# A change to a kernel

A Trainium2 kernel in Tile for eight cores. Each change is traced through the code before it is run; then its result is given, and at the end why.

## The inputs

From the reference program:

~~~python
kernel_name = 'mk_macaron_d1_jaxref_r4_af1aa5'
~~~

The reference program's inputs, by name, type and shape, before any split over the cores:

~~~text
L0_attn_x: bfloat16 [16, 1024, 256]
L0_attn_norm_w: bfloat16 [256]
L0_attn_w_in: bfloat16 [256, 1024]
L0_attn_conv_w: bfloat16 [512, 1, 4]
L0_attn_conv_b: bfloat16 [512]
L0_attn_w_x: bfloat16 [512, 48]
L0_attn_w_dt: bfloat16 [16, 512]
L0_attn_b_dt: bfloat16 [512]
L0_attn_A_log: bfloat16 [512, 16]
L0_attn_D: bfloat16 [512]
L0_attn_w_out: bfloat16 [512, 256]
L0_ffn_w_gate: bfloat16 [704, 256]
L0_ffn_w_up: bfloat16 [704, 256]
L0_ffn_w_down: bfloat16 [256, 704]
~~~

## The kernel

This version passes the check below.

~~~python
from concourse import bass, mybir
F32 = mybir.dt.float32
BF = mybir.dt.bfloat16
U16 = mybir.dt.uint16
I16 = mybir.dt.int16
F16 = mybir.dt.float16
RND = 1.5 * 2.0**32
A = mybir.AluOpType
AF = mybir.ActivationFunctionType
X = mybir.AxisListType.X
G = 4
AHEAD = 1500
EVERY = 2
CM = (1, 1, 1, 1, 1, 1, 1, 0)
CHUNKS = ((0, 0, 512), (1, 0, 512), (0, 512, 512), (1, 512, 512))
DM = 256
DI = 512
NS = 16
FI = 704
RMS_EPS = 1.1920928955078125e-07
def input_shard_spec():
    return {"L0_attn_x": (("core_a", "core_b", "hbm"), None, None)}
def kernel(tc, ins, outs):
    nc = tc.nc
    v, g_, s, pe = nc.vector, nc.gpsimd, nc.scalar, nc.tensor
    x_in = ins["L0_attn_x"]
    out = outs[0]
    import contextlib
    with contextlib.ExitStack() as st:
        cp = st.enter_context(tc.tile_pool(name="const", bufs=1))
        wp = st.enter_context(tc.tile_pool(name="work", bufs=2))
        ps = st.enter_context(tc.psum_pool(name="ps", bufs=2))
        dr = st.enter_context(tc.tile_pool(name="dr", bufs=2, space=bass.MemoryType.DRAM))
        ident = cp.tile([128, 128], BF, name="ident")
        v.memset(ident[:], 1.0)
        g_.affine_select(out=ident[:], in_=ident[:], compare_op=A.is_equal, fill=0.0, base=0, pattern=[[-1, 128]], channel_multiplier=1)
        ident2 = cp.tile([128, 128], BF, name="ident2")
        v.tensor_scalar(ident2[:], ident[:], 2.0, None, A.mult)
        mhalf = cp.tile([128, 2, G], F32, name="mhalf")
        v.memset(mhalf[:], -0.5)
        def quant(src, shape3, tag, bufs, ttag=None, stag=None, floor=1e-12, scale_eng=None, norm_eng=None):
            gg, J, B = shape3
            xn = wp.tile([128, gg, J, B], BF, name="xn", tag=tag, bufs=bufs)
            v.tensor_scalar(xn[:].bitcast(U16), src.bitcast(U16), 0x7FFF, None, A.bitwise_and)
            m8 = wp.tile([128, gg, J // 2, B], BF, name="m8", tag=ttag or tag + "t", bufs=4 if ttag else 2)
            v.tensor_tensor(m8[:], xn[:, :, 0:8, :], xn[:, :, 8:16, :], A.max)
            v.tensor_tensor(m8[:, :, 0:4, :], m8[:, :, 0:4, :], m8[:, :, 4:8, :], A.max)
            v.tensor_tensor(m8[:, :, 0:2, :], m8[:, :, 0:2, :], m8[:, :, 2:4, :], A.max)
            sc = wp.tile([128, 3, gg, B], BF, name="sc", tag=stag or tag + "s", bufs=2)
            v.tensor_tensor(sc[:, 0], m8[:, :, 0, :], m8[:, :, 1, :], A.max)
            v.tensor_scalar(sc[:, 1], sc[:, 0], 2.0**14 / 6.0, floor * 2.0**14, A.mult, A.max)
            with nc.allow_low_precision(reason="bf16 scale"):
                v.reciprocal(sc[:, 2], sc[:, 1])
            def bc(t):
                return t.unsqueeze(2).broadcast_to([128, gg, J, B])
            (norm_eng or v).tensor_tensor(xn[:].bitcast(F16), src, bc(sc[:, 2]), A.mult)
            v.tensor_scalar(xn[:].bitcast(I16), xn[:].bitcast(I16), RND, -RND, A.add, A.add)
            (scale_eng or v).tensor_tensor(xn[:], xn[:].bitcast(F16), bc(sc[:, 1]), A.mult)
            return xn
        wgu = cp.tile([128, 2, 2, 16, 44], BF, name="wgu")
        wd = cp.tile([128, 6, 256], BF, name="wd")
        def to_jb(wj, wr, engs):
            for i, e in enumerate(engs):
                o, r_ = wj[:, i, :, :], wr[:, i, :].rearrange("p (b j) -> p j b", j=16)
                (s.copy if e is s else e.tensor_copy)(o, r_)
        raws = {}
        def ffn_load():
            for w, key in enumerate(("L0_ffn_w_gate", "L0_ffn_w_up")):
                wr = wp.tile([128, 6, 256], BF, name="wr", tag="g", bufs=2)
                nc.sync.dma_start(out=wr[:, 0:5, :], in_=ins[key][0:640, :].rearrange("(i p) k -> p i k", p=128))
                nc.sync.dma_start(out=wr[0:64, 5, :], in_=ins[key][640:704, :])
                v.memset(wr[64:128, 5, :], 0.0)
                raws[w] = wr
            wr = wp.tile([128, 2, FI], BF, name="wr2", tag="hb", bufs=2)
            nc.sync.dma_start(out=wr[:], in_=ins["L0_ffn_w_down"][:, :].rearrange("(i p) k -> p i k", p=128))
            raws[2] = wr
        def up_weights(w, engs):
            wj = wp.tile([128, 6, 16, 16], BF, name="wj", tag="ht", bufs=3)
            to_jb(wj, raws[w], engs)
            q = quant(wj[:], (6, 16, 16), "cr", 4, "dg", "qhs")
            qf = q[:].rearrange("p i j b -> p i (j b)")
            for kt in range(2):
                pt = ps.tile([128, 704], BF, name="pt", tag="mm", bufs=2)
                for i in range(6):
                    r = 128 if i < 5 else 64
                    pe.transpose(pt[:, i * 128:i * 128 + r], qf[0:r, i, kt * 128:(kt + 1) * 128], ident[0:r, 0:r])
                s.copy(wgu[:, kt, w].rearrange("k j b -> k b j"), pt[:].rearrange("k (b j) -> k b j", j=16))
        def down_weights():
            wj = wp.tile([128, 2, 16, 44], BF, name="wj2", tag="ht", bufs=3)
            to_jb(wj, raws[2], (s, g_))
            q = quant(wj[:], (2, 16, 44), "cr", 4, "dg", "qhs")
            qf = q[:].rearrange("p i j b -> p i (j b)")
            for i in range(2):
                pt = ps.tile([128, 6, 128], BF, name="pt", tag="bv", bufs=2)
                for f in range(6):
                    r = 128 if f < 5 else 64
                    pe.transpose(pt[0:r, f, :], qf[:, i, f * 128:f * 128 + r], ident[:])
                s.copy(wd[:, 0:5, i * 128:(i + 1) * 128], pt[:, 0:5, :])
                s.copy(wd[0:64, 5, i * 128:(i + 1) * 128], pt[0:64, 5, :])
        state = cp.tile([128, 2, 4, 16], F32, name="state")
        def stats(xt, G, rms=False):
            bs = wp.tile([128, 4, 6], F32, name="bs", tag="bs", bufs=2)
            mv = wp.tile([128, 4, 2], F32, name="mv", tag="mv", bufs=2)
            for g in range(G):
                v.bn_stats(bs[:, g, :], xt[:, g, :])
            for g in range(G):
                v.bn_aggr(mv[:, g, :], bs[:, g, :])
            R = 2 if rms else 1
            rs = wp.tile([128, 2, 4], F32, name="rs", tag="rs", bufs=3)
            nm = wp.tile([128, 2, 4], F32, name="nm", tag="nm", bufs=3)
            for r in range(R):
                v.tensor_scalar(nm[:, r, 0:G], mv[:, 0:G, 0], -1.0, None, A.mult)
            v.tensor_scalar(rs[:, 0, 0:G], mv[:, 0:G, 1], 1e-5, None, A.add)
            if rms:
                v.tensor_scalar(rs[:, 1, 0:G], mv[:, 0:G, 1], 1.0 + RMS_EPS, 1e-5 * RMS_EPS, A.mult, A.add)
            g_.tensor_tensor(rs[:, 0:R, 0:G], rs[:, 0:R, 0:G], mhalf[:, 0:R, 0:G], A.pow)
            g_.tensor_tensor(nm[:, 0:R, 0:G], nm[:, 0:R, 0:G], rs[:, 0:R, 0:G], A.mult)
            return rs, nm
        def stats_act(xt, G, junk, rms=False, sums=None):
            if sums is None:
                sums = wp.tile([128, 4], F32, name="sums", tag="sums", bufs=3)
                for g in range(G):
                    s.activation(junk[:, g], xt[:, g, :], AF.Identity, accum_out=sums[:, g:g + 1])
            R = 2 if rms else 1
            nm = wp.tile([128, 2, 4], F32, name="nm", tag="nm", bufs=3)
            for r in range(R):
                g_.tensor_scalar(nm[:, r, 0:G], sums[:, 0:G], -1.0 / 256, None, A.mult)
            yield
            var = wp.tile([128, 4], F32, name="var", tag="sums", bufs=3)
            for g in range(G):
                s.activation(junk[:, g], xt[:, g, :], AF.Square, bias=nm[:, 0, g:g + 1], accum_out=var[:, g:g + 1])
            rs = wp.tile([128, 2, 4], F32, name="rs", tag="rs", bufs=3)
            g_.tensor_scalar(rs[:, 0, 0:G], var[:, 0:G], 1.0 / 256, 1e-5, A.mult, A.add)
            if rms:
                g_.tensor_scalar(rs[:, 1, 0:G], var[:, 0:G], (1.0 + RMS_EPS) / 256, 1e-5 * RMS_EPS, A.mult, A.add)
            g_.tensor_tensor(rs[:, 0:R, 0:G], rs[:, 0:R, 0:G], mhalf[:, 0:R, 0:G], A.pow)
            g_.tensor_tensor(nm[:, 0:R, 0:G], nm[:, 0:R, 0:G], rs[:, 0:R, 0:G], A.mult)
            return rs, nm
        def ffn_in(xt, G, alone):
            xl = wp.tile([128, G, 16, 16], BF, name="xl", tag="xl", bufs=2)
            if alone:
                rs, nm = stats(xt, G)
            else:
                rs, nm = yield from stats_act(xt, G, xl[:].rearrange("p g j b -> p g (j b)"))
            yield
            for g in range(G):
                s.activation(xl[:, g].rearrange("p j b -> p b j"), xt[:, g, :].rearrange("p (b j) -> p b j", j=16), AF.Identity, bias=nm[:, 0, g:g + 1], scale=rs[:, 0, g:g + 1])
            yield
            xq = quant(xl[:], (G, 16, 16), "qx", 2)
            xqf = xq[:].rearrange("p g j b -> p g (j b)")
            yield
            pt = ps.tile([128, 2, G, 128], BF, name="ptx", tag="tr", bufs=1)
            for k in range(2):
                for g in range(G):
                    pe.transpose(pt[:, k, g, :], xqf[:, g, k * 128:(k + 1) * 128], ident[:])
            xqT = wp.tile([128, 2, G, 128], BF, name="xqT", tag="xqT", bufs=2)
            s.copy(xqT[:], pt[:])
            return xqT
        group_end = []
        def together(acts, first, last):
            if group_end:
                tc.add_manual_dep(first.ins, group_end[-1].ins.name, mybir.DependencyInfo(mybir.DependencyClass.NoSync, mybir.DependencyReason.DATA), reason="groups")
            group_end.append(last)
            for i in acts:
                tc.add_manual_dep(i.ins, last.ins.name, mybir.DependencyInfo(mybir.DependencyClass.Sync, mybir.DependencyReason.DATA), reason="together")
        def ffn_up(xqT, G, alone):
            hs, gus = [], []
            for g in range(G):
                if g % 2 == 0:
                    gu = wp.tile([128, 2, 2, 2, 352], BF, name="gu", tag="gu", bufs=2)
                    gus.append(gu)
                    if alone:
                        hs.append(wp.tile([128, 2, 16, 44], BF, name="h", tag="hb", bufs=2))
                for hh in range(2):
                    pp = ps.tile([128, 2, 512], F32, name="pgu", tag="mm", bufs=2)
                    for w in range(2):
                        for k in range(2):
                            pe.matmul(pp[:, w, 0:352], xqT[:, k, g, :], wgu[:, k, w, hh * 8:hh * 8 + 8, :], start=k == 0, stop=k == 1)
                    if alone:
                        s.activation(gu[:, g % 2, 0, hh], pp[:, 0, 0:352], AF.Silu)
                        v.tensor_tensor(hs[-1][:, g % 2, hh * 8:hh * 8 + 8].rearrange("p j b -> p (j b)"), gu[:, g % 2, 0, hh], pp[:, 1, 0:352], A.mult)
                    else:
                        evac = s.copy(gu[:, g % 2, :, hh], pp[:, :, 0:352])
            if not alone:
                gfs = [gu[:].rearrange("p g w hh c -> p g w (hh c)") for gu in gus]
                for gf in gfs:
                    with tc.high_priority(offset=3 * AHEAD):
                        i = s.activation(gf[:, :, 0], gf[:, :, 0], AF.Silu)
                    tc.add_manual_dep(i.ins, evac.ins.name, mybir.DependencyInfo(mybir.DependencyClass.NoSync, mybir.DependencyReason.DATA), reason="one load")
                for gf in gfs:
                    h = wp.tile([128, 2, 16, 44], BF, name="h", tag="hb", bufs=2)
                    v.tensor_tensor(h[:].rearrange("p g j b -> p g (j b)"), gf[:, :, 0], gf[:, :, 1], A.mult)
                    hs.append(h)
            yield
            return hs
        def ffn_down(hs, xt, xo, alone, done=None, sums=None):
            for g2, h in zip(range(0, 2 * len(hs), 2), hs):
                hq = quant(h[:], (2, 16, 44), "qh", 2, scale_eng=v if alone else g_)
                yield
                hqf = hq[:].rearrange("p g j b -> p g (j b)")
                po = ps.tile([128, 2, 256], F32, name="po", tag="y" if alone else "mm", bufs=1 if alone else 2)
                for g in range(2):
                    pt = ps.tile([128, 6, 128], BF, name="pth", tag="bv" if alone else "tr", bufs=2 if alone else 1)
                    for f in range(6):
                        r = 128 if f < 5 else 64
                        pe.transpose(pt[0:r, f, :], hqf[:, g, f * 128:f * 128 + r], ident[:])
                    hT = wp.tile([128, 6, 128], BF, name="hT", tag="hT", bufs=2)
                    cpy = v.tensor_copy if alone and g else s.copy
                    cpy(hT[:, 0:5, :], pt[:, 0:5, :])
                    cpy(hT[0:64, 5, :], pt[0:64, 5, :])
                    for f in range(6):
                        r = 128 if f < 5 else 64
                        pe.matmul(po[:, g, :], hT[0:r, f, :], wd[0:r, f, :], start=f == 0, stop=f == 5 and sums is None)
                    if sums is not None:
                        pe.matmul(po[:, g, :], ident2[:], xt[:, g2 + g, :], start=False, stop=True)
                        s.activation(xo[:, g2 + g, :], po[:, g, :], AF.Identity, scale=0.5, accum_out=sums[:, g2 + g:g2 + g + 1])
                if sums is None:
                    v.scalar_tensor_tensor(xo[:, g2:g2 + 2, :], po[:], 0.5, xt[:, g2:g2 + 2, :], A.mult, A.add)
                if done is not None:
                    done(g2)
                yield
        tails = [cp.tile([128, 2, 3], BF, name=f"tail{i}") for i in range(2)]
        def front(x1, sums, sq, t0, T, first=False):
            G = T // 128
            xn = wp.tile([128, G, 256], BF, name="xnm", tag="xl", bufs=2)
            if sums is None:
                rs, nm = stats(x1, G, rms=True)
            else:
                rs, nm = yield from stats_act(x1, G, xn, True, sums)
            yield
            rs1 = wp.tile([128, 4], F32, name="rs1", tag="rs1", bufs=2)
            g_.tensor_scalar(rs1[:, 0:G], rs[:, 0, 0:G], 1.0, None, A.add)
            base = x1
            for g in range(G):
                s.activation(xn[:, g, :], x1[:, g, :], AF.Identity, bias=nm[:, 1, g:g + 1], scale=rs[:, 1, g:g + 1])
            for g in range(G):
                g_.tensor_scalar(base[:, g, :], x1[:, g, :], rs1[:, g:g + 1], nm[:, 0, g:g + 1], A.mult, A.add)
            yield
            pt = ps.tile([128, 2, G, 128], BF, name="ptn", tag="tr", bufs=1)
            for k in range(2):
                for g in range(G):
                    pe.transpose(pt[:, k, g, :], xn[:, g, k * 128:(k + 1) * 128], ident[:])
            xnT = wp.tile([128, 2, 3 + T], BF, name="xnT", tag="xnT", bufs=2)
            if t0 == 0:
                g_.memset(xnT[:, :, 0:3], 0.0)
            else:
                g_.tensor_copy(xnT[:, :, 0:3], tails[sq][:])
            s.copy(xnT[:, :, 3:3 + T], pt[:].rearrange("p k g t -> p k (g t)"))
            if t0 + T < 1024:
                g_.tensor_copy(tails[sq][:], xnT[:, :, T:T + 3])
            yield
            def z_group():
                acts, mms = [], []
                pzs = []
                for d2 in range(0, 4, 2):
                    pz = ps.tile([128, 2, T], F32, name="pz", tag="mm", bufs=2)
                    for dt in (d2, d2 + 1):
                        for k in range(2):
                            mms.append(pe.matmul(pz[:, dt - d2], wz[:, k, dt * 128:(dt + 1) * 128], xnT[:, k, 3:3 + T], start=k == 0, stop=k == 1))
                    pzs.append(pz)
                for pz in pzs:
                    sz = wp.tile([128, 2, T], BF, name="sz", tag="sz", bufs=4)
                    with tc.high_priority(offset=0 if first else 3 * AHEAD):
                        acts.append(s.activation(sz[:], pz[:], AF.Silu))
                    szs.extend([sz[:, 0], sz[:, 1]])
                if not first:
                    together(acts, mms[0], mms[-1])
            us, szs, acts, mms = [], [], [], []
            pus = []
            for d2 in range(0, 4, 2):
                pu = ps.tile([128, 2, T], F32, name="pcv", tag="mm", bufs=2)
                for dt in (d2, d2 + 1):
                    for k in range(2):
                        for tap in range(4):
                            mm = pe.matmul(pu[:, dt - d2], wcv[:, k, tap, dt * 128:(dt + 1) * 128], xnT[:, k, tap:tap + T], start=(k == 0 and tap == 0), stop=(k == 1 and tap == 3))
                            mms.append(mm)
                    pus.append(pu[:, dt - d2])
            for dt in range(4):
                u = wp.tile([128, T], BF, name="u", tag="u", bufs=8)
                with tc.high_priority(offset=3 * AHEAD):
                    acts.append(s.activation(u[:], pus[dt], AF.Silu, bias=cbf[:, dt:dt + 1]))
                us.append(u)
            if not first:
                together(acts, mms[0], mms[-1])
            yield
            px = ps.tile([48, T], F32, name="px", tag="mm", bufs=2)
            for dt in range(4):
                pe.matmul(px[:], wx[:, dt, :], us[dt][:], start=dt == 0, stop=dt == 3)
            xd = wp.tile([48, T], BF, name="xd", tag="xd", bufs=1)
            s.copy(xd[:], px[:])
            cd = dr.tile([16, T], BF, name="cd", tag="cd", bufs=2)
            nc.sync.dma_start(out=cd[:], in_=xd[32:48, :])
            Cr = []
            for q in range(4):
                cr = wp.tile([128, 4, T], BF, name="cr", tag="cr", bufs=4)
                nc.sync.dma_start(out=cr[:], in_=cd[q * 4:q * 4 + 4, :].unsqueeze(0).broadcast_to([128, 4, T]))
                Cr.append(cr)
            if not first:
                z_group()
            yield
            pb = ps.tile([128, G, 16], F32, name="pb", tag="mm", bufs=2)
            for tt in range(G):
                for dt in range(4):
                    pe.matmul(pb[:, tt, :], us[dt][:, tt * 128:(tt + 1) * 128], wx[:, dt, 16:32], start=dt == 0, stop=dt == 3)
            Bt = wp.tile([128, G, 16], BF, name="Bt", tag="Bt", bufs=2)
            s.copy(Bt[:], pb[:])
            dgs = []
            for q in range(4):
                dg = wp.tile([128, G, 4, 128], BF, name="dg", tag="dg", bufs=4)
                for h in range(0, G, 2):
                    (v if first and q < 2 else g_).tensor_tensor(
                        dg[:, h:h + 2], ident[:].unsqueeze(1).unsqueeze(1).broadcast_to([128, 2, 4, 128]),
                        Bt[:, h:h + 2, q * 4:q * 4 + 4].unsqueeze(3).broadcast_to([128, 2, 4, 128]), A.mult)
                dgs.append(dg)
            dls = []
            vT = wp.tile([128, G, DI], BF, name="vT", tag="vT", bufs=2)
            acts, mms = [], []
            yield
            pds = []
            for d2 in range(0, 4, 2):
                pd = ps.tile([128, 2, T], F32, name="pd", tag="mm", bufs=2)
                for dt in (d2, d2 + 1):
                    mms.append(pe.matmul(pd[:, dt - d2], wdt[:, dt * 128:(dt + 1) * 128], xd[0:16, :], start=True, stop=True))
                    pds.append(pd[:, dt - d2])
            for dt in range(4):
                dl = wp.tile([128, T], F32, name="dl", tag="dl", bufs=8)
                with tc.high_priority(offset=3 * AHEAD):
                    acts.append(s.activation(dl[:], pds[dt], AF.Softplus, bias=b2[:, dt:dt + 1]))
                dls.append(dl)
            if not first:
                together(acts, mms[0], mms[-1])
            for dt in range(4):
                yield
                vv = wp.tile([128, T], BF, name="vv", tag="vv", bufs=2)
                v.tensor_tensor(vv[:], dls[dt][:], us[dt][:], A.mult)
                pv = ps.tile([128, G, 128], BF, name="pv", tag="tr", bufs=1)
                for tt in range(G):
                    pe.transpose(pv[:, tt, :], vv[:, tt * 128:(tt + 1) * 128], ident[:])
                s.copy(vT[:, :, dt * 128:(dt + 1) * 128], pv[:])
            if first:
                z_group()
            return dict(us=us, szs=szs, Cr=Cr, dgs=dgs, dls=dls, vT=vT, base=base)
        cm = [0]
        def scan(f, x2, sq, t0, T):
            G = T // 128
            us, szs, Cr, dgs, dls, vT, base = (f[k] for k in ("us", "szs", "Cr", "dgs", "dls", "vT", "base"))
            pend = []
            pys = {}
            def emit_y(after):
                dt, q, gt = pend.pop(0)
                with contextlib.ExitStack() as es:
                    if after is not None:
                        es.enter_context(tc.issue_after(after))
                    if q == 0:
                        pys[dt] = ps.tile([128, T], F32, name="py", tag="y", bufs=1)
                        pe.matmul(pys[dt][:], diagD[:, dt, :], us[dt][:], start=True, stop=False)
                    es.enter_context(tc.high_priority(offset=AHEAD))
                    for i in range(4):
                        pe.matmul(pys[dt][:], ident[:], gt[:, i, :], start=False, stop=(q == 3 and i == 3))
                if q == 3:
                    v.tensor_tensor(szs[dt], szs[dt], pys[dt][:], A.mult)
            for dt in range(4):
                for q in range(4):
                    ht = wp.tile([128, 4, T], BF, name="ht", tag="ht", bufs=3)
                    for i in range(4):
                        n = q * 4 + i
                        dA = wp.tile([128, T], F32, name="dA", tag="dA", bufs=6)
                        s.activation(dA[:], dls[dt][:], AF.Exp, scale=nA[:, dt, n:n + 1])
                        pbv = ps.tile([128, T], F32, name="pbv", tag="bv", bufs=2)
                        with tc.high_priority(offset=AHEAD):
                          for tt in range(G):
                            last = pe.matmul(pbv[:, tt * 128:(tt + 1) * 128], vT[:, tt, dt * 128:(dt + 1) * 128], dgs[q][:, tt, i, :], start=True, stop=True)
                        init = 0.0 if t0 == 0 else state[:, sq, dt, n:n + 1]
                        v.tensor_tensor_scan(ht[:, i, :], dA[:], pbv[:], init, A.mult, A.add)
                        if i == 1 and len(pend) == 2:
                            emit_y(last.ins)
                        yield
                    if t0 + T < 1024:
                        g_.tensor_copy(state[:, sq, dt, q * 4:q * 4 + 4], ht[:, :, T - 1])
                    gt = wp.tile([128, 4, T], BF, name="gt", tag="g", bufs=2)
                    eng = CM[cm[0] % len(CM)] and g_ or v
                    cm[0] += 1
                    with tc.high_priority(offset=AHEAD if eng is g_ else 0):
                        eng.tensor_tensor(gt[:], ht[:], Cr[q][:], A.mult)
                    pend.append((dt, q, gt))
            while pend:
                emit_y(None)
            for h in range(G // 2):
                po = ps.tile([128, 2, 256], F32, name="pop", tag="y", bufs=1)
                for i in range(2):
                    tt = h * 2 + i
                    for dt in range(4):
                        pe.matmul(po[:, i, :], szs[dt][:, tt * 128:(tt + 1) * 128], wout[:, dt, :], start=dt == 0, stop=dt == 3)
                v.tensor_tensor(x2[:, h * 2:h * 2 + 2, :], base[:, h * 2:h * 2 + 2, :], po[:], A.add)
        def pre(sq, t0, T, first=False):
            G = T // 128
            xt = wp.tile([128, G, 256], BF, name="xt", tag="xt", bufs=2)
            nc.sync.dma_start(out=xt[:], in_=x_in[sq, t0:t0 + T, :].rearrange("(g p) d -> p g d", p=128))
            x1 = wp.tile([128, G, 256], F32, name="x1", tag="x1", bufs=4)
            if first:
                ffn_load()
                up_weights(0, (s, s, s, s, v, v))
            xqT = yield from ffn_in(xt, G, first)
            if first:
                up_weights(1, (s, s, s, v, g_, g_))
            hs = yield from ffn_up(xqT, G, first)
            if first:
                down_weights()
            sums = None if first else wp.tile([128, 4], F32, name="x1s", tag="x1s", bufs=2)
            yield from ffn_down(hs, xt, x1, first, sums=sums)
            return x1, sums
        def post(x2, sq, t0, T, lo=0, last=False):
            G = T // 128
            x2 = x2[:, lo // 128:(lo + T) // 128, :]
            t0 = t0 + lo
            ot = wp.tile([128, G, 256], BF, name="ot", tag="xt" if last else "ot", bufs=2 if last else 1)
            def send(g2):
                for gs in ((g2, g2 + 1),) if last else ((g2,), (g2 + 1,)):
                    evs = [wp.tile([128, 8, 256], BF, name="ev", tag="cr" if last else "ev", bufs=4 if last else 1) for _ in gs]
                    with tc.collective(replica_groups=[list(range(8))], shared_outs=[ev[:] for ev in evs], sems=1) as cc:
                        (recv,) = cc.sems
                        inc = 0
                        for g, ev in zip(gs, evs):
                            inc += cc.remote_dma_broadcast_einops(ev[:], ot[:, g, :], remote_sem=recv, repeat="R p f -> S p R f")
                        cc.wait_inc(recv, inc, acquire=[ev[:] for ev in evs])
                    for g, ev in zip(gs, evs):
                        ov = out[:, t0 + g * 128:t0 + g * 128 + 128, :].rearrange("(r b) p d -> b p r d", b=2)
                        nc.sync.dma_start(out=ov[sq], in_=ev[:])
            xqT = yield from ffn_in(x2, G, last)
            hs = yield from ffn_up(xqT, G, last)
            yield from ffn_down(hs, x2, ot, last, send)
        def weave(*gens):
            res, live = [None] * len(gens), dict(enumerate(gens))
            while live:
                for i, gen in list(live.items()):
                    try:
                        next(gen)
                    except StopIteration as e:
                        res[i] = e.value
                        del live[i]
            return res
        def pace(main, *gens):
            res, live, k = [None] * len(gens), list(enumerate(gens)), 0
            for _ in main:
                k += 1
                if k % EVERY == 0 and live:
                    i, gen = live.pop(0)
                    try:
                        next(gen)
                        live.append((i, gen))
                    except StopIteration as e:
                        res[i] = e.value
            for i, gen in live:
                (res[i],) = weave(gen)
            return res
        order = CHUNKS
        ((x1_0, _),) = weave(pre(*order[0], first=True))
        def load(name, shape, src):
            t = cp.tile(shape, BF, name=name)
            nc.sync.dma_start(out=t[:], in_=src)
            return t
        def wload(name, shape, src):
            t = wp.tile(shape, BF, name=name, tag="ht", bufs=3)
            nc.sync.dma_start(out=t[:], in_=src)
            return t
        win = wload("win", [128, 2, 1024], ins["L0_attn_w_in"][:, :].rearrange("(k p) d -> p k d", p=128))
        wout = load("wout", [128, 4, 256], ins["L0_attn_w_out"][:, :].rearrange("(k p) d -> p k d", p=128))
        wx = load("wx", [128, 4, 48], ins["L0_attn_w_x"][:, :].rearrange("(k p) d -> p k d", p=128))
        wdt = load("wdt", [16, 512], ins["L0_attn_w_dt"][:, :])
        alog = load("alog", [128, 4, 16], ins["L0_attn_A_log"][:, :].rearrange("(k p) n -> p k n", p=128))
        nw = load("nw", [128, 2], ins["L0_attn_norm_w"][:].rearrange("(k p) -> p k", p=128))
        cb = load("cb", [128, 4], ins["L0_attn_conv_b"][:].rearrange("(k p) -> p k", p=128))
        bdt = load("bdt", [128, 4], ins["L0_attn_b_dt"][:].rearrange("(k p) -> p k", p=128))
        Dp = load("Dp", [128, 4], ins["L0_attn_D"][:].rearrange("(k p) -> p k", p=128))
        cw = wp.tile([128, 512, 4], BF, name="cw", tag="g", bufs=2)
        nc.sync.dma_start(out=cw[:], in_=ins["L0_attn_conv_w"][:, :, :].rearrange("d o k -> o d k").broadcast_to([128, 512, 4]))
        nwf = cp.tile([128, 2], F32, name="nwf")
        v.tensor_copy(nwf[:], nw[:])
        cbf = cp.tile([128, 4], F32, name="cbf")
        v.tensor_copy(cbf[:], cb[:])
        b2 = cp.tile([128, 4], F32, name="b2")
        v.tensor_scalar(b2[:], bdt[:], 2.0, None, A.mult)
        Df = cp.tile([128, 4], F32, name="Df")
        v.tensor_copy(Df[:], Dp[:])
        nA = cp.tile([128, 4, 16], F32, name="nA")
        s.activation(nA[:], alog[:], AF.Exp)
        v.tensor_scalar(nA[:], nA[:], -1.0, None, A.mult)
        diagD = cp.tile([128, 4, 128], BF, name="diagD")
        for k in range(4):
            v.tensor_scalar(diagD[:, k, :], ident[:], Df[:, k:k + 1], None, A.mult)
        wz = cp.tile([128, 2, 512], BF, name="wz")
        wcv = cp.tile([128, 2, 4, 512], BF, name="wcv")
        for k in range(2):
            v.tensor_scalar(wz[:, k, :], win[:, k, 512:1024], nwf[:, k:k + 1], None, A.mult)
            v.tensor_scalar(win[:, k, 0:512], win[:, k, 0:512], nwf[:, k:k + 1], None, A.mult)
            for tap in range(4):
                g_.tensor_tensor(wcv[:, k, tap, :], win[:, k, 0:512], cw[:, :, tap], A.mult)
        fr = dict(enumerate(weave(front(x1_0, None, *order[0], first=True))))
        x1s = dict(enumerate(weave(pre(*order[1])), 1))
        x2s = {}
        n = len(order)
        for i in range(n):
            todo = []
            if i + 1 < n:
                (fr[i + 1],) = weave(front(*x1s.pop(i + 1), *order[i + 1]))
            if i > 0:
                todo.append((x2s, None, post(x2s.pop(i - 1), *order[i - 1])))
            if i + 2 < n:
                todo.append((x1s, i + 2, pre(*order[i + 2])))
            f = fr.pop(i)
            x2 = f["base"]
            res = pace(scan(f, x2, *order[i]), *(t[2] for t in todo))
            for (where, key, _), r in zip(todo, res):
                where[key] = r
            x2s[i] = x2
        x2 = x2s.pop(n - 1)
        sq, t0, T = order[-1]
        warm = wp.tile([128, 4], F32, name="warm", tag="rs1", bufs=2)
        s.activation(warm[:], mhalf[:, 0, :], AF.Silu)
        weave(*(post(x2, sq, t0, T // 2, lo, last=True) for lo in (0, T // 2)))
~~~

## The check

Each version is built for the chip and then run in the instruction-level simulator with its race detector on. The run must end, and the outputs must be finite and agree with the reference within bounds. A version can fail by a data race, a semaphore race, a deadlock, NaN or inf, wrong values, a read of memory that it has not written, or a refusal by the build. The simulator fills memory that was never written with NaN and refuses most reads of bytes that still belong to an earlier tile. Tile gives a tile its slot at its first write; tiles of one tag take their slots in the order in which the code first writes them, while other ready work may be reordered; a deadlock over slots is found when the kernel is built.

## Change 1, to the kernel above

~~~diff
--- before.py
+++ after.py
@@ -10,7 +10,7 @@
 X = mybir.AxisListType.X
 G = 4
 AHEAD = 1500
-EVERY = 2
+EVERY = 1
 CM = (1, 1, 1, 1, 1, 1, 1, 0)
 CHUNKS = ((0, 0, 512), (1, 0, 512), (0, 512, 512), (1, 512, 512))
 DM = 256
@@ -36,6 +36,7 @@
         g_.affine_select(out=ident[:], in_=ident[:], compare_op=A.is_equal, fill=0.0, base=0, pattern=[[-1, 128]], channel_multiplier=1)
         ident2 = cp.tile([128, 128], BF, name="ident2")
         v.tensor_scalar(ident2[:], ident[:], 2.0, None, A.mult)
+        junk = cp.tile([128, 256], BF, name="junk")
         mhalf = cp.tile([128, 2, G], F32, name="mhalf")
         v.memset(mhalf[:], -0.5)
         def quant(src, shape3, tag, bufs, ttag=None, stag=None, floor=1e-12, scale_eng=None, norm_eng=None):
@@ -116,11 +117,11 @@
             g_.tensor_tensor(rs[:, 0:R, 0:G], rs[:, 0:R, 0:G], mhalf[:, 0:R, 0:G], A.pow)
             g_.tensor_tensor(nm[:, 0:R, 0:G], nm[:, 0:R, 0:G], rs[:, 0:R, 0:G], A.mult)
             return rs, nm
-        def stats_act(xt, G, junk, rms=False, sums=None):
+        def stats_act(xt, G, rms=False, sums=None):
             if sums is None:
                 sums = wp.tile([128, 4], F32, name="sums", tag="sums", bufs=3)
                 for g in range(G):
-                    s.activation(junk[:, g], xt[:, g, :], AF.Identity, accum_out=sums[:, g:g + 1])
+                    s.activation(junk[:], xt[:, g, :], AF.Identity, accum_out=sums[:, g:g + 1])
             R = 2 if rms else 1
             nm = wp.tile([128, 2, 4], F32, name="nm", tag="nm", bufs=3)
             for r in range(R):
@@ -128,7 +129,7 @@
             yield
             var = wp.tile([128, 4], F32, name="var", tag="sums", bufs=3)
             for g in range(G):
-                s.activation(junk[:, g], xt[:, g, :], AF.Square, bias=nm[:, 0, g:g + 1], accum_out=var[:, g:g + 1])
+                s.activation(junk[:], xt[:, g, :], AF.Square, bias=nm[:, 0, g:g + 1], accum_out=var[:, g:g + 1])
             rs = wp.tile([128, 2, 4], F32, name="rs", tag="rs", bufs=3)
             g_.tensor_scalar(rs[:, 0, 0:G], var[:, 0:G], 1.0 / 256, 1e-5, A.mult, A.add)
             if rms:
@@ -137,12 +138,12 @@
             g_.tensor_tensor(nm[:, 0:R, 0:G], nm[:, 0:R, 0:G], rs[:, 0:R, 0:G], A.mult)
             return rs, nm
         def ffn_in(xt, G, alone):
-            xl = wp.tile([128, G, 16, 16], BF, name="xl", tag="xl", bufs=2)
             if alone:
                 rs, nm = stats(xt, G)
             else:
-                rs, nm = yield from stats_act(xt, G, xl[:].rearrange("p g j b -> p g (j b)"))
-            yield
+                rs, nm = yield from stats_act(xt, G)
+            yield
+            xl = wp.tile([128, G, 16, 16], BF, name="xl", tag="xl", bufs=2)
             for g in range(G):
                 s.activation(xl[:, g].rearrange("p j b -> p b j"), xt[:, g, :].rearrange("p (b j) -> p b j", j=16), AF.Identity, bias=nm[:, 0, g:g + 1], scale=rs[:, 0, g:g + 1])
             yield
@@ -222,14 +223,14 @@
         tails = [cp.tile([128, 2, 3], BF, name=f"tail{i}") for i in range(2)]
         def front(x1, sums, sq, t0, T, first=False):
             G = T // 128
-            xn = wp.tile([128, G, 256], BF, name="xnm", tag="xl", bufs=2)
             if sums is None:
                 rs, nm = stats(x1, G, rms=True)
             else:
-                rs, nm = yield from stats_act(x1, G, xn, True, sums)
+                rs, nm = yield from stats_act(x1, G, True, sums)
             yield
             rs1 = wp.tile([128, 4], F32, name="rs1", tag="rs1", bufs=2)
             g_.tensor_scalar(rs1[:, 0:G], rs[:, 0, 0:G], 1.0, None, A.add)
+            xn = wp.tile([128, G, 256], BF, name="xnm", tag="xl", bufs=2)
             base = x1
             for g in range(G):
                 s.activation(xn[:, g, :], x1[:, g, :], AF.Identity, bias=nm[:, 1, g:g + 1], scale=rs[:, 1, g:g + 1])
@@ -502,7 +503,7 @@
         for i in range(n):
             todo = []
             if i + 1 < n:
-                (fr[i + 1],) = weave(front(*x1s.pop(i + 1), *order[i + 1]))
+                todo.append((fr, i + 1, front(*x1s.pop(i + 1), *order[i + 1])))
             if i > 0:
                 todo.append((x2s, None, post(x2s.pop(i - 1), *order[i - 1])))
             if i + 2 < n:
~~~

### Trace

1. Hunks in order.
 - `EVERY = 1`: `pace` now advances one side generator at every scan yield.
 - `junk = cp.tile([128, 256], BF)`: new const tile, 512 B per partition.
 - `stats_act` loses its `junk` parameter. Both activation loops now write `junk[:]`.
 - `ffn_in`: the `xl` tile() call moves after the statistics and their yield (tag `xl`, 2 slots).
 - `front`: the `xn` tile() call (same tag) moves after the statistics. The call becomes `stats_act(x1, G, True, sums)`.
 - Main loop: `front(i+1)` is no longer run whole before `scan(i)`. It becomes the first side generator beside `post(i-1)` and `pre(i+2)`.

2. Call signatures. `def stats_act(xt, G, rms=False, sums=None)` receives `(x1, G, True, sums)` from `front` and `(xt, G)` from `ffn_in`. Both bind correctly. `front` with `sums` None occurs only for `x1_0`, where `stats` runs. `junk` is a closure name bound before any call. `junk[:]` is [128,256], equal to `xt[:, g, :]`; it is a BF SBUF output of ScalarE, which is legal.

3. Is `junk` a race? Its writers are only `s.activation`, four per call, from three interleaved generators, and nothing reads it. The Trainium skill's PSUM page says the ScalarE queue is strict FIFO, and Tile tracks each write-after-write on a tile. The useful results go to `accum_out`, into separate columns of `sums` or `var`. No stale value can reach an output.

4. Space, since the kernel is full. Const bytes per partition, padded to 32:
 - ident 256, ident2 256, junk 512, mhalf 32, wgu 5632, wd 3072, state 512, tails 64, wout 2048, wx 384, wdt 1024, alog 128, eight small tiles 256, nA 256, diagD 1024, wz 2048, wcv 8192. Sum 25696.
 - Work tags: xl 4096, qx 4096, qxt 2048, qxs 768, cr 16384, dg 16384, qhs 1152, g 8192, hb 5632, ht 12288, bs/mv/rs/nm/sums 544, xqT 4096, gu 11264, qh 5632, qht 2816, hT 3072, rs1 64, xnT 4160, sz 8192, u 8192, xd 1024, Bt 256, dl 16384, vT 8192, vv 2048, dA 12288, xt 4096, x1 16384, x1s 64, ot 2048, ev 4096. Sum 185952.
 - Total 211648. The Trainium skill's SBUF page gives about 208 KiB usable. The margin is about 1,200 B, so it fits on this count.

5. Bookkeeping of the loop.
 - i=0: `x1s` holds key 1; todo is front(1), pre(2). After `pace`, `fr[1]` and `x1s[2]` are set.
 - i=1: `fr.pop(1)` exists; todo is front(2), post(0), pre(3). `x2s.pop(0)` exists.
 - i=2: front(3), post(1). i=3: post(2) only.
 - `pace` indexes `res` by position, which matches `zip(todo, res)`. `scan` yields 64 times. The sides need about 12 + 10 + 10 resumptions, so they end inside the scan, and the remainder would be drained by `weave` anyway.

6. Do the fronts see the right carried data? `tails[0]` is written by front(0) and read by front(2); `tails[1]` by front(1) and front(3). `state` is touched only by `scan`. front(i+1) updates `base` in x1(i+1), while `scan(i)` writes x2 in x1(i) and `post(i-1)` reads x1(i-1): separate tiles. With x1(i+2) from `pre`, that is four x1 tiles against `bufs=4`; the fifth, x1(i+3), needs x1(i-1), whose post ended in the preceding round.

7. Can front(i+1) deadlock against the scan it now sits inside? Its `cr` and `dg` tiles (four slots each) need `Cr[0]` and `dgs[0]` of chunk i, last read at dt=3, q=0, in code after the requests. Does anything in scan(i) need those new tiles? `scan` reads only f's chunk-i tiles and allocates tags ht, dA, g, bv and y, none of which front(i+1) requests. So the scan reaches dt=3 and releases them. The slot order within `cr` stays chunk i, then i+1.
 The other front tags: u 8, dl 8, sz 4 and vT 2 each hold two chunks, so chunk i+1 needs only i-1, finished. `xd` (1 slot) of chunk i is read by earlier code alone.

8. The shared small tags with three round-robin generators, middle trip i=1 (f, p, q for front, post, pre).
 - Round 1: nm_f; sums_p, nm_p; sums_q, nm_q. Three nm slots filled.
 - Round 2: var_f, rs_f; var_p, rs_p; var_q, rs_q. `sums` order is sums_p, sums_q, var_f, var_p, var_q. The fourth needs sums_p, already consumed by nm_p; the fifth needs sums_q, likewise. rs uses its three slots.
 - Round 3: xn_f, xl_p, xl_q. xl_q needs xn_f's slot, released by the `ptn` transposes in round 4. Do those wait on anything behind xl_q? They need `tr`, whose earlier tenants are all evacuated by earlier code. No cycle; the request waits and proceeds.
 - Had xl been first written as the activation dump, it would have been held from round 1; writing the dump to `junk` removes that.

9. PSUM tags `mm` (2) and `tr` (1). `together` makes both pcv activations wait for the last matmul, so both mm slots are held at once. Could another mm tile slip between? The two pcv tiles are written with no `yield` between them, and the same holds for pz and for pd. In `ffn_down`, pth, po, pth run between yields too. No PSUM tile of these tags lives across a yield, so every release depends on code no later than its own segment, and the order is acyclic. The `group_end` chain sees fronts one after another, as no two fronts are live together.

10. hb, gu, qh between post and pre: gu is consumed in its own segment. h order is p0, p1, q0, q1; q0 needs the quant of p0, q1 the quant of p1. The qh order is p0, q0, p1, q1; p1 takes p0's slot after its transposes. That closes forward. x1s has two slots: x1s(i+1) read by front, x1s(i+2) written by pre.

11. Cross-core traffic: `send` sits in `post` only, and the emission is the same program on all cores. Blocked `cr` loads and output stores share the sync queue, but scan(i) reads the data of neither, so likely no ring forms.

12. Weighing. No fault is met. The riskiest new access is the third `xl` tenant beside `front`, closed by `xn = wp.tile(... tag="xl" ...)` now standing after the statistics, followed by the `ptn` transposes that release it. The space margin of about 1,200 B and unseen scheduler detail are the remaining risk. The forecast is that the version passes.

Verdict before the run: it passes the check (chance of passing: 82 in 100).

### Result

The version passed the check.

## Why change 1 passed

A near version deadlocked:

~~~text
concourse.bass_interp.DeadlockException: Deadlock detected!
Tile xnm_1957 (needed by I-2006, InstActivation from kernel.py::131) is waiting for a slot of tag 'xl' of pool 'work' (bufs=2); all of that tag's slots are held by xl_1970, xl_1989.
If the tiles on a line above must be live at the same time, raise bufs= for their tag or give some of them another tag.
Core 0, ins I-2011, InstTensorScalarPtr from kernel.py::133 deadlocked waiting for instruction I-2008, InstActivation from kernel.py::131 to complete in instruction I-2011
[cut]
~~~

From that version to this one (the hunks that bear on the fault; one other is left out):

~~~diff
--- before.py
+++ after.py
@@ -117,9 +118,9 @@
             g_.tensor_tensor(nm[:, 0:R, 0:G], nm[:, 0:R, 0:G], rs[:, 0:R, 0:G], A.mult)
             return rs, nm
-        def stats_act(xt, G, junk, rms=False, sums=None):
+        def stats_act(xt, G, rms=False, sums=None):
             if sums is None:
                 sums = wp.tile([128, 4], F32, name="sums", tag="sums", bufs=3)
                 for g in range(G):
-                    s.activation(junk[:, g], xt[:, g, :], AF.Identity, accum_out=sums[:, g:g + 1])
+                    s.activation(junk[:], xt[:, g, :], AF.Identity, accum_out=sums[:, g:g + 1])
             R = 2 if rms else 1
             nm = wp.tile([128, 2, 4], F32, name="nm", tag="nm", bufs=3)
@@ -129,5 +130,5 @@
             var = wp.tile([128, 4], F32, name="var", tag="sums", bufs=3)
             for g in range(G):
-                s.activation(junk[:, g], xt[:, g, :], AF.Square, bias=nm[:, 0, g:g + 1], accum_out=var[:, g:g + 1])
+                s.activation(junk[:], xt[:, g, :], AF.Square, bias=nm[:, 0, g:g + 1], accum_out=var[:, g:g + 1])
             rs = wp.tile([128, 2, 4], F32, name="rs", tag="rs", bufs=3)
             g_.tensor_scalar(rs[:, 0, 0:G], var[:, 0:G], 1.0 / 256, 1e-5, A.mult, A.add)
@@ -138,10 +139,10 @@
             return rs, nm
         def ffn_in(xt, G, alone):
-            xl = wp.tile([128, G, 16, 16], BF, name="xl", tag="xl", bufs=2)
             if alone:
                 rs, nm = stats(xt, G)
             else:
-                rs, nm = yield from stats_act(xt, G, xl[:].rearrange("p g j b -> p g (j b)"))
-            yield
+                rs, nm = yield from stats_act(xt, G)
+            yield
+            xl = wp.tile([128, G, 16, 16], BF, name="xl", tag="xl", bufs=2)
             for g in range(G):
                 s.activation(xl[:, g].rearrange("p j b -> p b j"), xt[:, g, :].rearrange("p (b j) -> p b j", j=16), AF.Identity, bias=nm[:, 0, g:g + 1], scale=rs[:, 0, g:g + 1])
@@ -223,12 +224,12 @@
         def front(x1, sums, sq, t0, T, first=False):
             G = T // 128
-            xn = wp.tile([128, G, 256], BF, name="xnm", tag="xl", bufs=2)
             if sums is None:
                 rs, nm = stats(x1, G, rms=True)
             else:
-                rs, nm = yield from stats_act(x1, G, xn, True, sums)
+                rs, nm = yield from stats_act(x1, G, True, sums)
             yield
             rs1 = wp.tile([128, 4], F32, name="rs1", tag="rs1", bufs=2)
             g_.tensor_scalar(rs1[:, 0:G], rs[:, 0, 0:G], 1.0, None, A.add)
+            xn = wp.tile([128, G, 256], BF, name="xnm", tag="xl", bufs=2)
             base = x1
             for g in range(G):
~~~

The easiest place to break was tag `xl`, two slots, with `front`, `post` and `pre` now interleaved. The deciding rule is stated with the check: a tile gets its slot at its first write, and tiles of one tag are first written in code order.

In the near version the statistics' dump was that first write. `front` receives `sums`, so it skips the Identity loop, and its `xnm` was first written by the Square activation, one resumption later. `post` and `pre` had already written their Identity dumps into `xl_1970` and `xl_1989`. The message says this: I-2006, at the Square line, waits for a slot those two hold.

Neither could be released. Likely the cycle closes through tag `sums`: the same Square lines first write `var`, and front's `var` precedes the other two, whose Squares must run before their `xl` is normalised and read by `quant`. The message names the holders but not this link.

Here `s.activation(junk[:], ...)` takes the dump. The first writes are the normalising activations, in order xnm, post's xl, pre's xl. The third can take xnm's slot after the `ptn` transposes, which need nothing from it.

In the kernel before the change, `weave(front(...))` ran alone, so the code first wrote and last read `xnm` ahead of the other two tenants.

On a chip. No chip run of this version is shown, and a pass in the simulator leaves that open.

The trace in hindsight. Step 8 decided it: it lists the xl order with real rounds and sees that a dump as first write "would have been held from round 1", which the near version's message bears out. It does not derive the other half, that front's own first write came a round later.

Step 6 is false in "the fifth, x1(i+3)": `CHUNKS` has four entries, `pre` runs four times, so four x1 tiles fill `bufs=4` and no fifth exists. Step 12 credits the place of the `xn = wp.tile(...)` call; a slot is given at the first write, so what closes the cycle is the dump going to `junk`. Two counts are also off, without effect: step 3's "four per call" is eight where `ffn_in` calls `stats_act`, since both loops run, and step 9's "both pcv activations" are four, over two `mm` tiles.

Recounted and right: 25696 + 185952 = 211648 bytes, about 1,200 under about 212,800; 64 scan yields; 12, 10 and 10 resumptions. The build accepting the kernel settles the doubt about space and slot cycles.

To carry over. When generators that share a small tag are newly interleaved, list the tag's first writes, scratch dumps included, in code order, and check that each holder can be released without an instruction that waits behind a later tenant.
